# A change to a kernel

A Trainium2 kernel in raw Bass. Each change is traced through the code before it is run; then its result is given, and at the end why.

## The inputs

From the reference program:

~~~python
kernel_name = 'mk_sandwich_d2_jaxref_r8_a190e8'
~~~

The reference program's inputs, by name, type and shape:

~~~text
L0_attn_x: float32 [4, 1024, 128]
L0_attn_norm_w: float32 [128]
L0_attn_norm_b: float32 [128]
L0_attn_qkv_w: float32 [384, 128]
L0_attn_qkv_b: float32 [384]
L0_attn_proj_w: float32 [128, 128]
L0_attn_proj_b: float32 [128]
L0_ffn_w_up: float32 [512, 128]
L0_ffn_w_down: float32 [128, 512]
L1_attn_Wq: float32 [128, 128]
L1_attn_bq: float32 [128]
L1_attn_Wk: float32 [128, 128]
L1_attn_bk: float32 [128]
L1_attn_Wv: float32 [128, 128]
L1_attn_bv: float32 [128]
L1_attn_Wo: float32 [128, 128]
L1_attn_bo: float32 [128]
L1_ffn_Wg: float32 [128, 24]
L1_ffn_W1: float32 [24, 128, 512]
L1_ffn_b1: float32 [24, 512]
L1_ffn_W2: float32 [24, 512, 128]
L1_ffn_b2: float32 [24, 128]
L1_ffn_ln_hid_w: float32 [4, 512]
L1_ffn_ln_hid_b: float32 [4, 512]
L1_ffn_ln_out_w: float32 [128]
L1_ffn_ln_out_b: float32 [128]
~~~

## The kernel

This version passes the check below. Parts that the changes do not touch are left out, as marked.

~~~python
from contextlib import ExitStack
import numpy as np
import concourse.bass as bass
from concourse import mybir
F32 = mybir.dt.float32
BF16 = mybir.dt.bfloat16
I32 = mybir.dt.int32
ALU = mybir.AluOpType
ACT = mybir.ActivationFunctionType
AX = mybir.AxisListType
P = 128
B, L, D = 4, 1024, 128
T = B * L // P
TB = L // P
FF = 512
FC = FF // P
CH = 512
# ... lines 18 to 20 left out
HEADS, HD = 16, 8
NQ = HEADS // 4
class Chain:
    def __init__(self, engine, sem):
        self.engine, self.sem, self.n = engine, sem, 0
    def mark(self, op):
        op.then_inc(self.sem, 1)
        self.n += 1
        return op
    def wait(self):
        self.engine.wait_ge(self.sem, self.n)
    def run(self, op):
        self.mark(op)
        self.wait()
# ... lines 35 to 38 left out
def finish_stats(nc, chain, st, mean, vn, t1, t2, n=D):
# ... lines 40 to 45 left out
def clear_semaphores(pool, R):
    for s in R.pop("used", ()):
        pool.sem_clear(s)
# ... lines 49 to 52 left out
    for _ in range(3):
# ... lines 54 to 58 left out
        sb = lambda n, s, d=F32: ctx.enter_context(nc.sbuf_tensor(n, s, d))
        pb = lambda n: ctx.enter_context(nc.psum_tensor(n, [P, 512], F32))
        used = []
        sem = lambda n: used.append(ctx.enter_context(nc.semaphore(n))) or used[-1]
        X, ident, ones = R["X"], R["ident"], R["ones"]
# ... lines 64 to 69 left out
        rows = sb("a_rows", [1, 3, P])
        rows2 = sb("a_rows2", [1, 2, P])
        bvf = sb("a_bvf", [P, 1])
        st = sb("a_st", [P, T, 6])
# ... lines 74 to 85 left out
        pT = [pb("a_pt0"), pb("a_pt1")]
        pG, pR, pS, pM = pb("a_pg"), pb("a_pr"), pb("a_ps"), pb("a_pm")
# ... lines 88 to 96 left out
        r_mm, r_done, b_read = sem("r_mm"), sem("r_done"), sem("b_read")
        t1_mm, t1_done, s_mm, nm_done, exp_done, w_done = (sem(n) for n in (
            "t1_mm", "t1_done", "s_mm", "nm_done", "exp_done", "w_done"))
        m_mm, m_done, n_mm, n_done = sem("m_mm"), sem("m_done"), sem("n_mm"), sem("n_done")
        o_mm, o_read, abs_done, abs_mm = sem("o_mm"), sem("o_read"), sem("abs_done"), sem("abs_mm")
        r_ready, ln_done, nmr_done, y_done = sem("r_ready"), sem("ln_done"), sem("nmr_done"), sem("y_done")
        vs, ps = sem("a_vec"), sem("a_pool")
        block = ctx.enter_context(nc.Block())
        @block.sync
        def _(sp):
            for b in range(B):
                sp.dma_start(X[:, b * TB:(b + 1) * TB, :],
                             A["x"][b * L:(b + 1) * L, :].rearrange("(t p) d -> p t d", p=P)).then_inc(x_in[b], 16)
# ... lines 110 to 148 left out
        def _(pool):
            nc.gpsimd.memset(R["c_eps"], EPS).then_inc(ones_done, 1)
            nc.gpsimd.memset(R["c_eps2"], EPS * EPS).then_inc(ones_done, 1)
            nc.gpsimd.memset(R["c_ln_eps"], LN_EPS).then_inc(ones_done, 1)
            nc.gpsimd.memset(ones[:], 1.0).then_inc(ones_done, 1)
            nc.gpsimd.memset(Z[:, :, D:D + 1], 1.0).then_inc(ones_done, 1)
            nc.gpsimd.memset(ident[:], 0.0).then_inc(ps, 1)
            pool.wait_ge(ps, 1)
            nc.gpsimd.affine_select(out=ident[:], in_=ident[:], compare_op=ALU.not_equal, fill=1.0,
                                    base=0, pattern=[[-1, P]], channel_multiplier=1).then_inc(ident_done, 1)
            for b in range(B):
                pool.wait_ge(r_ready, b + 1)
                for t in range(b * TB, (b + 1) * TB):
                    y = nc.gpsimd.tensor_scalar(Y[:, t, :], X[:, t, :], mean[:, t:t + 1], r1[:, t:t + 1],
                                                ALU.subtract, ALU.mult)
                y.then_inc(ln_done, 1)
            for b in range(B - 1):
                tb = slice(b * TB, (b + 1) * TB)
                pool.wait_ge(y_done, b + 1)
                nc.gpsimd.tensor_tensor(X[:, tb, :], X[:, tb, :], Y[:, tb, :], ALU.add).then_inc(ps, 1)
            pool.wait_ge(ps, B)
# ... lines 170 to 367 left out
def feed_forward(nc, R, A):
    with ExitStack() as ctx:
        sb = lambda n, s, d=F32: ctx.enter_context(nc.sbuf_tensor(n, s, d))
        pb = lambda n: ctx.enter_context(nc.psum_tensor(n, [P, 512], F32))
        used = []
        sem = lambda n: used.append(ctx.enter_context(nc.semaphore(n))) or used[-1]
        X, ident, ones = R["X"], R["ident"], R["ones"]
        Z = sb("f_z", [P, T, D])
        ZT = sb("f_zt", [P, B * L])
        H = sb("f_h", [P, 2, FC, CH])
        SQ = sb("f_sq", [P, 3, FC, CH])
        O = sb("f_o", [P, T, D])
        st = sb("f_st", [P, T, 6])
        mean, v128, r1, r2, t1, t2, ssq, mean2, q1, q2, nmr = (sb(f"f_s{i}", [P, T]) for i in range(11))
        PARTS = (slice(0, 3 * TB), slice(3 * TB, T))
        pT = [pb("f_pt0"), pb("f_pt1")]
# ... lines 384 to 388 left out
        up_mm, h_done, sq_done, down_mm, o_read = (sem(n) for n in (
            "up_mm", "h_done", "sq_done", "down_mm", "o_read"))
# ... lines 391 to 393 left out
        vs, ps = sem("f_vec"), sem("f_pool")
        block = ctx.enter_context(nc.Block())
# ... lines 396 to 433 left out
        def _(pool):
            clear_semaphores(pool, R)
            for k in range(NCH):
                pool.wait_ge(sq_done, FC * (k + 1))
                nc.gpsimd.tensor_tensor(SQ[:, k % 3, 0:2, :], SQ[:, k % 3, 0:2, :], SQ[:, k % 3, 2:4, :], ALU.add
                                        ).then_inc(ps, 1)
                pool.wait_ge(ps, k + 1)
                nc.gpsimd.tensor_tensor(SQ[:, k % 3, 0, :], SQ[:, k % 3, 0, :], SQ[:, k % 3, 1, :], ALU.add
                                        ).then_inc(sqs_done, 1)
            pool.wait_ge(u2_done, 1)
            nc.gpsimd.tensor_tensor(X[:, 2 * TB:3 * TB, :], X[:, 2 * TB:3 * TB, :], Z[:, 2 * TB:3 * TB, :], ALU.add
                                    ).then_inc(ps, 1)
            for b in range(2):
                tb = slice(b * TB, (b + 1) * TB)
                pool.wait_ge(u_done, b + 1)
                nc.gpsimd.tensor_tensor(X[:, tb, :], X[:, tb, :], Z[:, tb, :], ALU.add).then_inc(ps, 1)
            pool.wait_ge(ps, NCH + 3)
# ... lines 451 to 527 left out
        def _(pe):
# ... lines 529 to 544 left out
            def down(k):
# ... lines 546 to 548 left out
                for j in range(4):
                    for f in range(FC):
                        last = mm(pD[k % 2][:, j * P:(j + 1) * P], H[:, k % 2, f, j * P:(j + 1) * P],
                                  R["down_t"][:, f * P:(f + 1) * P], start=f == 0, stop=f == FC - 1)
                last.then_inc(down_mm, 1)
            def sums(k):
# ... lines 555 to 557 left out
                for j in range(4):
                    last = mm(pQ[k % 2][:, j:j + 1], SQ[:, k % 3, 0, j * P:(j + 1) * P], ones[:, 0:1],
# ... lines 560 to 576 left out
SCALE = float(HD) ** -0.5
MAX_SHIFT = 20.0
SPLIT_Q = (0, 0, 0, 1, 1, 2)
SPLIT_K = (0, 1, 2, 0, 1, 0)
RUNS = ((0, 3), (3, 2), (5, 1))
ROW_SHIFT = 8 * len(SPLIT_Q)
ROWS_QK = ROW_SHIFT + 3
def load_queries(queue, S, Q, b, c, ts, sem):
    for a in range(2):
        src = S["q"][b, a, :, :, ts].rearrange("g (r n h) t -> (g r) n h t", n=NQ, h=2)[:, c, :, :]
        queue.dma_start(Q[64 * a:64 * a + ROW_SHIFT, :, :], src).then_inc(sem, 16)
def load_keys(queue, S, K, b, c, sem):
    for a in range(2):
        for g, count in RUNS:
            src = S["k"][b, a, 0:count, :, :].rearrange("s (r n h) t -> (s r) n h t", n=NQ, h=2)[:, c, :, :]
            queue.dma_start(K[64 * a + 8 * g:64 * a + 8 * (g + count), :, :], src).then_inc(sem, 16)
def load_shifts(queue, S, Q, b, c, ts, sem):
    for a in range(2):
        queue.dma_start(Q[64 * a + ROW_SHIFT:64 * a + ROWS_QK, :, :], S["sh"][b, :, 8 * a + 2 * c:8 * a + 2 * c + 2, ts]
                        ).then_inc(sem, 16)
DMAS_Q = 2
DMAS_K = 2 * len(RUNS)
UNITS = B * NQ
def second_projections(nc, R, A, S):
    with ExitStack() as ctx:
        sb = lambda n, s, d=F32: ctx.enter_context(nc.sbuf_tensor(n, s, d))
        pb = lambda n: ctx.enter_context(nc.psum_tensor(n, [P, 512], F32))
        used = []
        sem = lambda n: used.append(ctx.enter_context(nc.semaphore(n))) or used[-1]
        X, ident = R["X"], R["ident"]
        Z = sb("b_z", [P, T, D])
        ZT = sb("b_zt", [P, B * L])
        wab = sb("b_wab", [P, 4, P])
        wv = sb("b_wv", [P, P])
        bab = sb("b_bab", [P, 4])
        bv = sb("b_bv", [P, P])
        cs = sb("b_cs", [P, 2, L])
        blk = sb("b_blk", [P, HEADS], BF16)
        ta, tb_, q, r = (sb(f"b_{n}", [P, 2, CH]) for n in ("ta", "tb", "q", "r"))
# ... lines 616 to 624 stand in the diff
        mean, v128, r1, t1, t2 = (sb(f"b_s{i}", [P, T]) for i in range(5))
        pT = [pb("b_pt0"), pb("b_pt1")]
        pA = [pb("b_pa0"), pb("b_pa1")]
# ... lines 628 to 639 stand in the diff
        block = ctx.enter_context(nc.Block())
        @block.sync
        def _(sp):
            for dst, src in ((wab, "w_ab"), (wv, "wv1_t"), (bab, "b_ab"), (cs, "cos_sin"), (blk, "head_sum")):
                sp.dma_start(dst[:], A[src]).then_inc(w_in, 16)
            sp.dma_start(bv[:], A["bv1"].partition_broadcast(P)).then_inc(w_in, 16)
# ... lines 646 to 652 stand in the diff
                sp.wait_ge(mid_done, i + 1)
                for a in range(2):
                    rows = slice(64 * a, 64 * a + 64)
                    if w == 0:
                        for run, (g, count) in enumerate(RUNS):
                            sp.dma_start(S["q"][b, a, g:g + count, :, ts].rearrange("g p t -> p g t"),
                                         parts[rows, slot(i), run:run + 1, ts].broadcast_to([64, count, CH])
                                         ).then_inc(part_out[slot(i)], 16)
                    else:
                        sp.dma_start(S["k"][b, a, :, :, ts].rearrange("s p t -> p s t"), parts[rows, slot(i), :, ts]
# ... lines 663 to 677 stand in the diff
                tb = slice(b * TB, (b + 1) * TB)
                act.wait_ge(var_done, b + 1)
                nc.scalar.activation(r1[:, tb], v128[:, tb], ACT.Sqrt, bias=R["c_eps"],
                                     scale=1.0 / D).then_inc(std_done, 1)
            def zt(k):
# ... lines 683 to 690 stand in the diff
                nc.scalar.copy(N2[:, w, k * CH:(k + 1) * CH], pN[32 * w:32 * w + HEADS, :]).then_inc(n_read, 1)
            def mid(i):
                act.wait_ge(r_done, i + 1)
                nc.scalar.copy(part(i, 1), r[:, i % 2, :]).then_inc(mid_done, 1)
# ... lines 695 to 721 left out
        def _(pool):
            clear_semaphores(pool, R)
            nc.gpsimd.memset(pad[:], 0.0).then_inc(pad_done, 1)
            def last_part(i):
                pool.wait_ge(mid_done, i + 1)
                nc.gpsimd.tensor_tensor(part(i, 2), r[:, i % 2, :], part(i, 1),
                                        ALU.subtract).then_inc(lo_done, 1)
            for i in range(2 * NCH):
                pool.wait_ge(ab_read, 2 * i + 2)
                if i >= 2:
                    pool.wait_ge(sq_done, i - 1)
                    pool.wait_ge(r_done, i - 1)
                nc.gpsimd.tensor_tensor(q[:, i % 2, :], ta[:, i % 2, :], tb_[:, i % 2, :], ALU.add).then_inc(q_done, 1)
                if i >= 2:
                    last_part(i - 2)
            last_part(2 * NCH - 2)
            last_part(2 * NCH - 1)
        @block.vector
        def _(v):
# ... lines 741 to 755 left out
            def rotate(i):
# ... lines 757 to 763 left out
                nc.vector.scalar_tensor_tensor(tb_[:, i % 2, :], pB[i % 2][:], bab[:, 2 * w + 1:2 * w + 2],
                                               cs[:, 1, t0:t0 + CH], ALU.add, ALU.mult).then_inc(ab_read, 1)
            def value(k):
                v.wait_ge(v_mm, k + 1)
                nc.vector.tensor_tensor(
# ... lines 769 to 771 left out
                    ALU.add).then_inc(v_read, 1)
            def remainder(i):
                v.wait_ge(hi_done, i + 1)
                if i >= 2:
                    v.wait_ge(mid_done, i - 1)
                    v.wait_ge(lo_done, i - 1)
                nc.vector.tensor_tensor(r[:, i % 2, :], q[:, i % 2, :], part(i, 0),
                                        ALU.subtract).then_inc(r_done, 1)
# ... lines 780 to 793 stand in the diff
            rotate(0)
            value(0)
            for i in range(2 * NCH):
# ... lines 797 to 803 left out
                remainder(i)
                if i % 4 == 1 and b < B:
# ... lines 806 to 818 stand in the diff
        def _(pe):
            mm = nc.tensor.matmul
# ... lines 821 to 827 left out
            def norms(i):
                q0 = 32 * (i % 2)
                if i >= 2:
                    pe.wait_ge(n_read, i - 1)
                pe.wait_ge(sq_done, i + 1)
# ... lines 833 to 835 left out
            for k in range(NCH):
                pe.wait_ge(zt_done, k + 1)
                for w in range(2):
# ... lines 839 to 844 left out
                    if w == 0:
                        if k >= 1:
                            pe.wait_ge(v_read, k)
                        for j in range(4):
                            last = mm(pV[:, j * P:(j + 1) * P], ZT[:, (4 * k + j) * P:(4 * k + j + 1) * P], wv[:],
                                      start=True, stop=True)
                        last.then_inc(v_mm, 1)
# ... lines 852 to 856 left out
            norms(2 * NCH - 1)
            pe.wait_ge(n_read, 2 * NCH)
# ... lines 859 to 938 stand in the diff
NX = 4
TH = TB // 2
LATE = ((6, 0, 0), (8, 1, 0), (22, 2, 1), (25, 3, 1))
RING = 3
# ... lines 943 to 951 left out
BUFFER = {slot: n % RING for n, slot in enumerate(SLOTS)}
GR = 4
GT = T // GR
NE = 24
CAP = -(-2 * GT * P // NE)
ROWS = 96
EB = 4
NB = NE // EB
TPB = 3
NT = NB * TPB
NXS = 4
FLIGHT = 4
EARLY = 6
# ... lines 965 to 978 left out
def gather(nc, R, k, dst, rows, idx, op=ALU.bypass):
    if k >= FLIGHT:
        landed(nc.gpsimd, R, k - FLIGHT)
    nc.gpsimd.indirect_dma_start(dst, None, rows, bass.IndirectOffsetOnAxis(ap=idx, axis=0),
                                 compute_op=op).then_inc(R["landed"][k % FLIGHT], 16)
# ... lines 984 to 988 left out
class Room:
    def __init__(self, *parts):
        self.parts, self.used = parts, [0] * len(parts)
    def take(self, *shape, dtype=F32):
        n = int(np.prod(shape))
        words = n if dtype in (F32, I32) else n // 2
        k = next(i for i, ap in enumerate(self.parts) if self.used[i] + words <= ap.shape[-1])
        flat = self.parts[k][:, self.used[k]:self.used[k] + words]
        self.used[k] += words
        if dtype != F32:
            flat = flat.bitcast(dtype)
        names = "abcd"[:len(shape)]
        return flat.rearrange("p (" + " ".join(names) + ") -> p " + " ".join(names), **dict(zip(names, shape)))
class Routes:
    def __init__(self, room, buffers):
        self.HOT = [room.take(2 * GT, ROWS) for _ in range(buffers)]
        self.PAY = [room.take(2 * GT, 3, NE) for _ in range(buffers)]
        self.LP = room.take(2 * GT, 2, NE)
        self.M = room.take(2 * GT, 2, NE, dtype=BF16)
        self.PF = room.take(2, GT + 1, 2 * NE, dtype=BF16)
        self.p2, self.valid, self.sl, self.row, self.low, self.base, self.g = (room.take(2 * GT, 2) for _ in range(7))
        self.zs, self.gs = room.take(2 * GT), room.take(2 * GT)
        self.VAL = room.take(2 * GT, 2, 3)
        self.tok_i, self.tok = room.take(2 * GT, dtype=I32), room.take(2 * GT)
        self.pos_i, self.pos = room.take(ROWS, dtype=I32), room.take(ROWS)
        self.MAP = room.take(3, NB, EB)[0:ROWS]
        self.Mt = self.M.rearrange("p (h i) k e -> p h i (k e)", h=2)
# ... lines 1016 to 1028 left out
    def __init__(self, nc, v, c, R, W, pair):
        self.nc, self.v, self.c, self.R, self.W, self.pair = nc, v, c, R, W, pair
        flat = lambda ap: ap.rearrange("p h b r k -> p (h b r) k")[:, 2 * GT * pair:2 * GT * (pair + 1)]
        self.EX, self.eidx, self.quarter, self.take = (flat(R["EX"]), flat(R["eidx"]), flat(R["quarter"]),
                                                       R["take"][:, 2 * GT * pair:2 * GT * (pair + 1), :])
# ... lines 1034 to 1097 left out
        nc, R, MAP = self.nc, self.R, self.W.MAP
# ... lines 1099 to 1107 left out
        nc, R = self.nc, self.R
# ... lines 1109 to 1118 left out
    last = mm(o[:, NE:2 * NE], R["onesb"], W.PF[:, h % 2, GT, 0:NE], start=False, stop=True)
# ... lines 1120 to 1124 left out
        last = nc.tensor.matmul(bank[0:ROWS, 0:3 * NE], W.HOT[h % n][:, m, :], W.PAY[h % n][:, m, :, :].rearrange("p q e -> p (q e)"),
                                start=m == 0, stop=m == 2 * GT - 1)
# ... lines 1127 to 1131 left out
        last = nc.tensor.matmul(bank[ROWS:P, j * 3 * NB:(j + 1) * 3 * NB], R["ident"][0:ROWS, 32 * j:32 * j + 32],
                                W.MAP[:, :, :, EB - 1], start=True, stop=True)
    last.then_inc(R["last_mm"], 1)
def late_products(nc, pe, R, OT, k, i, bank):
# ... lines 1136 to 1139 left out
    for j in range(TH):
        if i % 2 == 0:
            last = nc.tensor.transpose(bank[:, j * P:(j + 1) * P], (R["O"], None, R["SO"])[i][:, j, :], R["ident"][:])
        if i == 1:
            last = nc.tensor.matmul(bank[:, j * P:(j + 1) * P], OT[:, j * P:(j + 1) * P], R["wo"][:], start=True, stop=True)
        if i == 3:
            last = nc.tensor.matmul(bank[:, j * NE:(j + 1) * NE], OT[:, j * P:(j + 1) * P], R["wg"][:], start=True, stop=True)
    last.then_inc(R["late_mm"], 1)
class LateChain:
    def __init__(self, nc, v, c, R, OT, banks):
        self.nc, self.v, self.c, self.R, self.OT, self.banks = nc, v, c, R, OT, banks
        self.st, self.top, self.ix, self.low, self.LG = (R[n] for n in ("l_st", "l_top", "l_ix", "l_low", "l_lg"))
        self.mean, self.v128, self.r1, self.t1, self.t2 = R["l_small"]
    def read(self, p, i):
        nc, R = self.nc, self.R
# ... lines 1155 to 1177 left out
    def output_normed(self):
        SO = self.R["SO"]
# ... lines 1180 to 1184 left out
        x = self.R["X"][:, self.tiles(p), :]
# ... lines 1186 to 1192 left out
    def choices(self, p):
        nc, c, R = self.nc, self.c, self.R
# ... lines 1195 to 1209 left out
        last = nc.vector.tensor_copy(R["quarter"][:, hs, b, :, :], grouped(self.low[:]))
        if b < B - 1:
            c.run(last)
        else:
            last.then_inc(R["ex_ready"], 1)
            self.v.wait_ge(R["ex_ready"], p // B + 1)
def second_scores(nc, R, A, S):
# ... lines 1217 to 1224 stand in the diff
        rec = sb("s_rec", [P, 4, 4])
        OT = sb("s_ot", [P, CH])
        wsum = sb("s_wsum", [P, NE])
        iota_i = sb("s_iota", [P, NE], I32)
        O, W1, W2 = R["O"], R["W1"], R["W2"]
        room = Room(W2[:, EARLY:NE].rearrange("p e c d -> p (e c d)"))
        W = Routes(room, 2)
        bf, bd = room.take(FF + D), room.take(FF + D)
        bsum = room.take(1)
        pS = [ctx.enter_context(nc.psum_tensor(f"s_ps{i}", [P, 2 * CH], F32)) for i in range(RING)]
        acc = [ctx.enter_context(nc.psum_tensor(f"s_acc{i}", [P, CH], F32)) for i in range(2)]
# ... lines 1236 to 1247 stand in the diff
        def over_halves(engine, half):
            half(0, True)
            with engine.Fori(1, UNROLLED) as k:
                half(k, False)
            for k in range(UNROLLED, HB):
# ... lines 1253 to 1273 stand in the diff
                    sp.dma_start(bf, A["b12"]).then_inc(b_in, 16)
                    sp.dma_start(R["lnh"][:], A["ln_hid"]).then_inc(R["ln_in"], 16)
                    sp.dma_start(W1[:], A["w1"].rearrange("e d f -> d e f")).then_inc(R["w_in"], 16)
                    w2(slice(0, EARLY))
                if n % NQ == NQ - 1 and n >= 2 * NQ - 1:
                    token_rows(sp, R, n // NQ - 1)
            sp.wait_ge(split_done, 6)
            sp.wait_ge(R["rows_done"], 2)
# ... lines 1282 to 1292 stand in the diff
                        act.wait_ge(scores, k * (2 * G) + (2 * g + pair + 1))
                        if pair == 0 and (g >= 4 or not first):
                            act.wait_ge(av_done, k * G + (g - 3))
                        nc.scalar.activation(E[g % 4][:, 2 * pair:2 * pair + 2, :],
                                             pS[BUFFER["score", 2 * g + pair]][:].rearrange("p (a s) -> p a s", a=2),
                                             ACT.Exp, scale=SCALE).then_inc(exp_done, 1)
            half(0, True)
            with act.Fori(1, UNROLLED) as k:
                half(k, False)
            exponents(nc, act, R, 0)
            with act.Fori(UNROLLED, HB) as k:
                half(k, False)
        @block.gpsimd
        def _(pool):
# ... lines 1307 to 1314 left out
            pool.wait_ge(c_done, 2)
            nc.gpsimd.tensor_copy(R["iota"], iota_i[:]).then_inc(c_done, 1)
# ... lines 1317 to 1322 stand in the diff
                nc.gpsimd.affine_select(out=I3[:], in_=I3[:], compare_op=ALU.not_equal, fill=1.0, base=-32 * q,
                                        pattern=[[-1, NE]], channel_multiplier=1).then_inc(one_done, 1)
# ... lines 1325 to 1327 left out
            nc.gpsimd.tensor_tensor(bd, bf, BS[:], ALU.subtract).then_inc(split_done, 1)
# ... lines 1329 to 1332 left out
            nc.gpsimd.tensor_tensor(bd[64:P, :], bd[64:P, :], BS[64:P, :], ALU.subtract).then_inc(split_done, 1)
# ... lines 1334 to 1344 left out
        @block.vector
        def _(v):
# ... lines 1347 to 1352 stand in the diff
                nc.vector.tensor_copy(V4[n % 2][:, :, :, 0:HD],
                                      R["V"][:, n // NQ % B * NQ + n % NQ, :, :].rearrange("p t (h e) -> p t h e", h=4)
# ... lines 1355 to 1426 left out
        def _(pe):
# ... lines 1428 to 1440 left out
                if what == "late":
                    pe.wait_ge(R["late_read"], k * NX + (i + 1 - NX))
# ... lines 1443 to 1450 stand in the diff
                    rows = slice(64 * a, 64 * a + ROWS_QK)
                    last = nc.tensor.matmul(pS[BUFFER["score", 2 * g + pair]][:, a * CH:(a + 1) * CH],
                                            K[c % 2][rows, pair, j * P:(j + 1) * P],
                                            Q[c % 2][rows, pair, :], start=True, stop=True)
                last.then_inc(scores, 1)
            def av(k, first, g):
                c, hu, j = g // TB, g // TB, g % TB
                if j == 0:
                    pe.wait_ge(v_staged, k * NQ + (c + 1))
# ... lines 1460 to 1462 left out
                for h in range(4):
                    last = nc.tensor.matmul(acc[hu % 2][32 * h:32 * h + 32, :], V4[c % 2][:, j, h, :],
                                            E[g % 4][:, h, :], start=j == 0, stop=j == TB - 1)
                last.then_inc(av_done, 1)
            def transposes(k, first, hu):
                pe.wait_ge(acc_read, k * HU + (hu + 1))
                for t in range(4):
                    last = nc.tensor.transpose(output_bank(hu % HU)[:, t * P:(t + 1) * P],
# ... lines 1471 to 1501 left out
            def half(k, first):
                unrolled = isinstance(k, int) and k >= UNROLLED
                for g in range(G):
# ... lines 1505 to 1514 left out
                    for step, i, halves in LATE:
                        if g == step and not first:
                            pe.wait_ge(o_done, k * HU + halves)
                            buffer_free(k, first, ("late", i))
# ... lines 1519 to 1524 stand in the diff
            transposes(HB - 1, False, HU - 1)
def token_rows(sp, R, p):
# ... lines 1527 to 1530 left out
    sp.dma_start(R["x_rows"][t:t + TH].rearrange("t p d -> p t d"), R["X"][:, t:t + TH, :]).then_inc(R["x_saved"], 16)
def expert_layers(nc, R, A, DR):
    with ExitStack() as ctx:
        sb = lambda n, s, d=F32: ctx.enter_context(nc.sbuf_tensor(n, s, d))
        pb = lambda n: ctx.enter_context(nc.psum_tensor(n, [P, 512], F32))
        sem = lambda n: ctx.enter_context(nc.semaphore(n))
# ... lines 1537 to 1546 stand in the diff
        GA = quarters[0:NGA]
        places = [q.rearrange("p (t d) -> p t d", d=D) for q in quarters]
        base = lambda h, half, i: places[(0 if h == GR - 1 else NGA) + 2 * i + half]
        YN, XO = (lambda h, half: base(h, half, 0)), (lambda h, half: base(h, half, 1))
        spare = X[:].rearrange("p t d -> p (t d)")
# ... lines 1552 to 1554 left out
        OT = space.take(CH)
# ... lines 1556 to 1573 left out
        vs = sem("e_vec")
        block = ctx.enter_context(nc.Block())
# ... lines 1576 to 1582 left out
        def _(sp):
# ... lines 1584 to 2029 left out
def build(nc, A, out):
    with ExitStack() as ctx:
        sb = lambda n, s, d=F32: ctx.enter_context(nc.sbuf_tensor(n, s, d))
        consts = sb("consts", [P, 8])
        R = {
            "X": sb("x_res", [P, T, D]), "ident": sb("ident", [P, P]), "ones": sb("ones", [P, P]),
            "c_eps": consts[:, 0:1], "c_eps2": consts[:, 1:2], "c_ln_eps": consts[:, 2:3],
        }
        with nc.sbuf_tensor("up_t", [P, FF], F32) as R["up_t"], nc.sbuf_tensor("down_t", [P, FF], F32) as R["down_t"]:
            first_attention(nc, R, A)
            feed_forward(nc, R, A)
        flag = sb("flag", [1, 8], I32)
        R["flag"] = flag[0:1, 0:1]
        R["V"] = sb("v_all", [P, UNITS, TB, 32])
# ... lines 2044 to 2051 stand in the diff
        R["landed"] = [ctx.enter_context(nc.semaphore(f"landed{i}")) for i in range(FLIGHT)]
        R["W1"], R["W2"] = sb("w_1", [P, NE, FF]), sb("w_2", [P, NE, FC, D])
        R["x_tokens"] = [nc.dram_tensor(f"x_tokens{i}", (T // 2, P, D), F32, kind="Internal").ap() for i in range(2)]
# ... lines 2055 to 2060 left out
        R["take"], R["lnh"] = sb("take", [P, T, 2], I32), sb("ln_hid", [P, 2, GR, FC])
# ... lines 2062 to 2069 left out
        DR = {"out": out,
              "h": [nc.dram_tensor(f"h_rows{h}", (NT, P, FF), F32, kind="Internal").ap() for h in range(GR)],
              "y": [nc.dram_tensor(f"y_rows{h}", (NE, ROWS, D), F32, kind="Internal").ap() for h in range(GR)]}
        second_scores(nc, R, A, S)
        expert_layers(nc, R, A, DR)
def layout(inputs):
# ... lines 2076 to 2078 left out
    got = {
# ... lines 2080 to 2088 left out
    a2, dim, n, pair = np.meshgrid(range(2), range(8), range(4), range(2), indexing="ij")
    head = (4 * n + 2 * pair + a2).ravel()
# ... lines 2091 to 2094 left out
    got["w_ab"] = f(np.stack([a["L1_attn_" + w][r].T for w, _, r in order], axis=1))
    got["b_ab"] = f(np.stack([a["L1_attn_" + c][r] for _, c, r in order], axis=1))
    inv = (np.float32(1) / np.power(np.float32(10000), np.arange(0, HD, 2, dtype=np.float32) / np.float32(HD)))
    angle = np.outer(np.arange(L, dtype=np.float32), inv).astype(np.float32)
# ... lines 2099 to 2105 stand in the diff
    got["bo"] = f(a["L1_attn_bo"])
    got["w_gate"] = f(a["L1_ffn_Wg"])
    got["w1"] = f(a["L1_ffn_W1"])
    got["w2"] = f(a["L1_ffn_W2"])
# ... lines 2110 to 2116 left out
def kernel(**inputs):
# ... lines 2118 to 2121 left out
    A = {k: nc.dram_tensor(f"in_{k}", z.shape, mybir.dt.from_np(z.dtype), kind="ExternalInput").ap()
# ... lines 2123 to 2127 left out
~~~

## The check

Each version is built for the chip and then run in the instruction-level simulator with its race detector on. The run must end, and the outputs must be finite and agree with the reference within bounds. A version can fail by a data race, a semaphore race, a deadlock, NaN or inf, wrong values, a read of memory that it has not written, or a refusal by the build. The simulator fills memory that was never written with NaN and refuses most reads of bytes that still belong to an earlier tile. The race detector takes semaphore waits and drains, with what follows from them, as order. Queue order serves between TensorE's matmuls and transposes, except in the row-tile case below; on another engine it does not order a compute instruction's write after an earlier compute instruction's read, whatever the distance. It also counts as data races, when nothing orders them, two engines on one PSUM bank and 32-partition quadrant, reads included; two matmuls from different row tiles of one tiling mode into one bank and quadrant; and two Pool instructions in which different Q7 cores both read or both write the same 16 partitions, the cores being counted from each operand's start partition. A wait on an engine's compute instruction covers its earlier compute instructions. Most reads of SBUF or PSUM bytes last written under another tensor's name are refused, padding included.

## Change 1, to the kernel above

~~~diff
--- before.py
+++ after.py
@@ -616,9 +616,8 @@
         sq = sb("b_sq", [P, 2, CH], BF16)
         parts = sb("b_parts", [P, 4, 3, L], BF16)
         N2 = sb("b_n2", [HEADS, 2, B * L])
-        m2 = sb("b_m2", [HEADS, L])
         sh = sb("b_sh", [HEADS, B, L], BF16)
-        kmax, mmax = sb("b_kmax", [HEADS, B]), sb("b_mmax", [HEADS, B])
+        top = sb("b_top", [HEADS, 2, B])
         ok = sb("b_ok", [HEADS, 2])
         pad = sb("b_pad", [HEADS, L], BF16)
         st = sb("b_st", [P, T, 6])
@@ -628,12 +627,12 @@
         pB = [pb("b_pb0"), pb("b_pb1")]
         pN, pV = pb("b_pn"), pb("b_pv")
         (w_in, var_done, std_done, z_done, zt_mm, zt_done, ab_mm, ab_read, q_done, hi_done, r_done, mid_done,
-         lo_done, sq_done, n_mm, n_read, v_mm, v_read, m2_done, sh_done, m_done, pad_done, sh_out,
+         lo_done, sq_done, n_mm, n_read, v_mm, v_read, kmax_done, sh_done, pad_done,
          ok_done, ok_mm) = (sem("b_" + n) for n in (
              "w_in", "var_done", "std_done", "z_done", "zt_mm", "zt_done", "ab_mm", "ab_read", "q_done", "hi_done",
-             "r_done", "mid_done", "lo_done", "sq_done", "n_mm", "n_read", "v_mm", "v_read", "m2_done", "sh_done",
-             "m_done", "pad_done", "sh_out", "ok_done", "ok_mm"))
-        part_out = [sem(f"b_part_out{i}") for i in range(4)]
+             "r_done", "mid_done", "lo_done", "sq_done", "n_mm", "n_read", "v_mm", "v_read", "kmax_done", "sh_done",
+             "pad_done", "ok_done", "ok_mm"))
+        part_out, shift_out, pad_out = R["part_out"], R["shift_out"], R["pad_out"]
         vs = sem("b_vec")
         slot = lambda i: 2 * (i // 4 % 2) + i % 2
         part = lambda i, n: parts[:, slot(i), n, (i // 2 % 2) * CH:(i // 2 % 2 + 1) * CH]
@@ -646,7 +645,16 @@
             sp.wait_ge(pad_done, 1)
             for b in range(B):
                 for s in range(1, 3):
-                    sp.dma_start(S["sh"][b, s], pad[:]).then_inc(sh_out, 16)
+                    sp.dma_start(S["sh"][b, s], pad[:]).then_inc(pad_out, 16)
+            for i in range(2):
+                for a in range(2):
+                    sp.dma_start(R["K"][i][64 * a + ROW_SHIFT:64 * a + ROWS_QK, :, :],
+                                 A["minus_ones"].rearrange("s (h t) -> s h t", h=2)).then_inc(R["ones_in"], 16)
+            def first_unit(c):
+                for i in range(2):
+                    sp.wait_ge(part_out[i], 2 * 16 * (6, 2)[i])
+                load_queries(sp, S, R["Q"][c], 0, c, slice(0, CH), R["qk_in"][c])
+                load_keys(sp, S, R["K"][c], 0, c, R["qk_in"][c])
             def parts_row(i):
                 b, w, ts = i // 4, i % 2, slice(i // 2 % 2 * CH, (i // 2 % 2 + 1) * CH)
                 sp.wait_ge(lo_done, i + 1)
@@ -663,15 +671,14 @@
                                      ).then_inc(part_out[slot(i)], 16)
             def shift_row(b):
                 sp.wait_ge(sh_done, b + 1)
-                sp.dma_start(S["sh"][b, 0], sh[:, b, :]).then_inc(sh_out, 16)
+                sp.dma_start(S["sh"][b, 0], sh[:, b, :]).then_inc(shift_out[b], 16)
             for i in range(2 * NCH):
                 parts_row(i)
                 if i % 4 == 3 and i >= 7:
                     shift_row(i // 4 - 1)
+                if i in (8, 10):
+                    first_unit(i // 2 - 4)
             shift_row(B - 1)
-            sp.wait_ge(sh_out, B * 3 * 16)
-            for i in range(4):
-                sp.wait_ge(part_out[i], B // 2 * 2 * 16 * (6, 2)[i % 2])
         @block.scalar
         def _(act):
             def std(b):
@@ -683,8 +690,9 @@
                 act.wait_ge(zt_mm, k + 1)
                 nc.scalar.copy(ZT[:, k * CH:(k + 1) * CH], pT[k % 2][:]).then_inc(zt_done, 1)
             def shift(b):
-                act.wait_ge(m2_done, b + 1)
-                nc.scalar.activation(m2[:], m2[:], ACT.Sqrt).then_inc(m_done, 1)
+                act.wait_ge(kmax_done, b + 1)
+                nc.scalar.activation(sh[:, b, :], N2[:, 0, b * L:(b + 1) * L], ACT.Sqrt,
+                                     scale=top[:, 1, b:b + 1]).then_inc(sh_done, 1)
             def norms(i):
                 k, w = i // 2, i % 2
                 act.wait_ge(n_mm, i + 1)
@@ -780,14 +788,8 @@
             def bounds(b):
                 tb = slice(b * L, (b + 1) * L)
                 v.wait_ge(n_read, 4 * b + 4)
-                c.run(nc.vector.tensor_reduce(kmax[:, b:b + 1], N2[:, 1, tb], AX.X, ALU.max))
-                if b >= 1:
-                    v.wait_ge(sh_done, b)
-                nc.vector.tensor_scalar(m2[:], N2[:, 0, tb], kmax[:, b:b + 1], None, ALU.mult).then_inc(m2_done, 1)
-            def shifts(b):
-                v.wait_ge(m_done, b + 1)
-                c.mark(nc.vector.tensor_reduce(mmax[:, b:b + 1], m2[:], AX.X, ALU.max))
-                nc.vector.tensor_scalar(sh[:, b, :], m2[:], -1.0, None, ALU.mult).then_inc(sh_done, 1)
+                nc.vector.tensor_reduce(top[:, 1, b:b + 1], N2[:, 1, tb], AX.X, ALU.max).then_inc(kmax_done, 1)
+                c.mark(nc.vector.tensor_reduce(top[:, 0, b:b + 1], N2[:, 0, tb], AX.X, ALU.max))
             stats(0)
             normed(0)
             v.wait_ge(w_in, 6 * 16)
@@ -806,13 +808,12 @@
                     normed(b)
                 if i % 4 == 2 and i >= 6:
                     bounds(i // 4 - 1)
-                if i % 4 == 3 and i >= 7:
-                    shifts(i // 4 - 1)
             bounds(B - 1)
-            shifts(B - 1)
+            v.wait_ge(kmax_done, B)
             c.wait()
-            c.run(nc.vector.tensor_reduce(ok[:, 0:1], mmax[:], AX.X, ALU.max))
-            nc.vector.tensor_scalar(ok[:, 1:2], ok[:, 0:1], MAX_SHIFT / SCALE, None, ALU.is_le).then_inc(ok_done, 1)
+            c.run(nc.vector.tensor_tensor(top[:, 0, :], top[:, 0, :], top[:, 1, :], ALU.mult))
+            c.run(nc.vector.tensor_reduce(ok[:, 0:1], top[:, 0, :], AX.X, ALU.max))
+            nc.vector.tensor_scalar(ok[:, 1:2], ok[:, 0:1], (MAX_SHIFT / SCALE) ** 2, None, ALU.is_le).then_inc(ok_done, 1)
             v.wait_ge(ok_mm, 1)
             c.run(nc.vector.tensor_scalar(R["flag"], pN[0:1, 0:1], HEADS - 0.5, None, ALU.is_lt))
         @block.tensor
@@ -859,80 +860,85 @@
             pe.wait_ge(ok_done, 1)
             mm(pN[0:1, 0:1], ok[:, 1:2], R["ones"][0:HEADS, 0:1], start=True, stop=True).then_inc(ok_mm, 1)
         R["used"] = used
-def exact_maxima(nc, R, S):
-    with ExitStack() as ctx:
-        sb = lambda n, s, d=F32: ctx.enter_context(nc.sbuf_tensor(n, s, d))
-        sem = lambda n: ctx.enter_context(nc.semaphore(n))
-        Q, K = sb("m_q", [P, 2, L], BF16), sb("m_k", [P, 2, L], BF16)
-        mt = sb("m_mt", [P, TB, 4])
-        neg, rest = sb("m_neg", [4, L]), sb("m_rest", [4, L])
-        parts = sb("m_parts", [4, 3, L], BF16)
-        pS = [ctx.enter_context(nc.psum_tensor(f"m_ps{i}", [P, 1024], F32)) for i in range(2)]
-        pT = ctx.enter_context(nc.psum_tensor("m_pt", [P, 1024], F32))
-        qk_in, s_mm, max_done, t_mm, parts_done, shift_out, vs = (sem("m_" + n) for n in (
-            "qk_in", "s_mm", "max_done", "t_mm", "parts_done", "shift_out", "vec"))
-        block = ctx.enter_context(nc.Block())
-        NS = TB * 4
-        @block.gpsimd
-        def _(pool):
-            clear_semaphores(pool, R)
-        @block.sync
-        def _(sp):
-            slow = sp.value_load(R["flag"], min_val=0, max_val=1)
-            with sp.If(slow > 0):
-                for u in range(UNITS):
-                    b, n = u // NQ, u % NQ
-                    load_queries(sp, S, Q, b, n, slice(0, L), qk_in)
-                    load_keys(sp, S, K, b, n, qk_in)
-                    sp.wait_ge(parts_done, u + 1)
-                    for h in range(4):
-                        head = 8 * (h % 2) + 2 * n + h // 2
-                        sp.dma_start(S["sh"][b, :, head:head + 1, :].rearrange("s o t -> o s t"), parts[h:h + 1, :, :]
-                                     ).then_inc(shift_out, 16)
-                    sp.wait_ge(shift_out, 64 * (u + 1))
-        @block.vector
-        def _(v):
-            slow = v.value_load(R["flag"], min_val=0, max_val=1)
-            with v.If(slow > 0):
-                with v.Fori(0, UNITS) as n:
-                    for i in range(NS):
-                        v.wait_ge(s_mm, n * NS + (i + 1))
-                        nc.vector.tensor_reduce(mt[:, i // 4, i % 4:i % 4 + 1], pS[i % 2][:], AX.X,
-                                                ALU.max, negate=True).then_inc(max_done, 1)
-                    v.wait_ge(t_mm, n + 1)
-                    nc.vector.tensor_copy(neg[:], pT[0:4, :]).then_inc(vs, 1)
-                    v.wait_ge(vs, n * 5 + 1)
-                    nc.vector.tensor_copy(parts[:, 0, :], neg[:]).then_inc(vs, 1)
-                    v.wait_ge(vs, n * 5 + 2)
-                    nc.vector.tensor_tensor(rest[:], neg[:], parts[:, 0, :], ALU.subtract).then_inc(vs, 1)
-                    v.wait_ge(vs, n * 5 + 3)
-                    nc.vector.tensor_copy(parts[:, 1, :], rest[:]).then_inc(vs, 1)
-                    v.wait_ge(vs, n * 5 + 4)
-                    nc.vector.tensor_tensor(rest[:], rest[:], parts[:, 1, :], ALU.subtract).then_inc(vs, 1)
-                    v.wait_ge(vs, n * 5 + 5)
-                    nc.vector.tensor_copy(parts[:, 2, :], rest[:]).then_inc(parts_done, 1)
-                    v.wait_ge(parts_done, n + 1)
-        @block.tensor
-        def _(pe):
-            slow = pe.value_load(R["flag"], min_val=0, max_val=1)
-            with pe.If(slow > 0):
-                with pe.Fori(0, UNITS) as n:
-                    pe.wait_ge(qk_in, n * (16 * (DMAS_Q + DMAS_K)) + 16 * (DMAS_Q + DMAS_K))
-                    for i in range(NS):
-                        st, h = i // 4, i % 4
-                        pair, a = h // 2, h % 2
-                        rows = slice(64 * a, 64 * a + ROW_SHIFT)
-                        if i >= 2:
-                            pe.wait_ge(max_done, n * NS + (i - 1))
-                        for half in range(2):
-                            last = nc.tensor.matmul(pS[i % 2][:, half * CH:(half + 1) * CH],
-                                                    Q[rows, pair, st * P:(st + 1) * P],
-                                                    K[rows, pair, half * CH:(half + 1) * CH], start=True, stop=True)
-                        last.then_inc(s_mm, 1)
-                    pe.wait_ge(max_done, n * NS + NS)
-                    for st in range(TB):
-                        last = nc.tensor.transpose(pT[0:4, st * P:(st + 1) * P], mt[:, st, :], R["ident"][:])
-                    last.then_inc(t_mm, 1)
+class ExactMaxima:
+    def __init__(self, nc, R, S, room, banks, sem, again):
+        self.nc, self.R, self.S, self.again = nc, R, S, again
+        self.NS = TB * 4
+        self.Q, self.K = room.take(2, L, dtype=BF16), room.take(2, L, dtype=BF16)
+        self.mt = room.take(TB, 4)
+        self.top, self.rest = room.take(L)[0:4], room.take(L)[0:4]
+        self.parts = room.take(3, L, dtype=BF16)[0:4]
+        self.pS, self.pT = banks[0:2], banks[2]
+        self.qk_in, self.s_mm, self.max_done, self.t_mm, self.parts_done, self.shift_out, self.vs = (
+            sem("m_" + n) for n in ("qk_in", "s_mm", "max_done", "t_mm", "parts_done", "shift_out", "vec"))
+    def sync(self, sp):
+        nc, R, S = self.nc, self.R, self.S
+        slow = sp.value_load(R["flag"], min_val=0, max_val=1)
+        with sp.If(slow > 0):
+            for i in range(4):
+                sp.wait_ge(R["part_out"][i], B // 2 * 2 * 16 * (6, 2)[i % 2])
+            for b in range(B):
+                sp.wait_ge(R["shift_out"][b], 16)
+            for u in range(UNITS):
+                b, n = u // NQ, u % NQ
+                load_queries(sp, S, self.Q, b, n, slice(0, L), self.qk_in)
+                load_keys(sp, S, self.K, b, n, self.qk_in)
+                sp.wait_ge(self.parts_done, u + 1)
+                for h in range(4):
+                    head = 8 * (h % 2) + 2 * n + h // 2
+                    sp.dma_start(S["sh"][b, :, head:head + 1, :].rearrange("s o t -> o s t"), self.parts[h:h + 1, :, :]
+                                 ).then_inc(self.shift_out, 16)
+                sp.wait_ge(self.shift_out, 64 * (u + 1))
+            for c in range(2):
+                sp.wait_ge(R["qk_in"][c], 16 * (DMAS_Q + DMAS_K + 2))
+                load_shifts(sp, S, R["Q"][c], 0, c, slice(0, CH), self.again)
+    def vector(self, v):
+        nc, R, NS = self.nc, self.R, self.NS
+        mt, top, rest, parts, vs = self.mt, self.top, self.rest, self.parts, self.vs
+        slow = v.value_load(R["flag"], min_val=0, max_val=1)
+        with v.If(slow > 0):
+            with v.Fori(0, UNITS) as n:
+                for i in range(NS):
+                    v.wait_ge(self.s_mm, n * NS + (i + 1))
+                    nc.vector.tensor_reduce(mt[:, i // 4, i % 4:i % 4 + 1], self.pS[i % 2][:], AX.X,
+                                            ALU.max).then_inc(self.max_done, 1)
+                v.wait_ge(self.t_mm, n + 1)
+                nc.vector.tensor_copy(top, self.pT[0:4, :]).then_inc(vs, 1)
+                v.wait_ge(vs, n * 5 + 1)
+                nc.vector.tensor_copy(parts[:, 0, :], top).then_inc(vs, 1)
+                v.wait_ge(vs, n * 5 + 2)
+                nc.vector.tensor_tensor(rest, top, parts[:, 0, :], ALU.subtract).then_inc(vs, 1)
+                v.wait_ge(vs, n * 5 + 3)
+                nc.vector.tensor_copy(parts[:, 1, :], rest).then_inc(vs, 1)
+                v.wait_ge(vs, n * 5 + 4)
+                nc.vector.tensor_tensor(rest, rest, parts[:, 1, :], ALU.subtract).then_inc(vs, 1)
+                v.wait_ge(vs, n * 5 + 5)
+                nc.vector.tensor_copy(parts[:, 2, :], rest).then_inc(self.parts_done, 1)
+                v.wait_ge(self.parts_done, n + 1)
+    def tensor(self, pe):
+        nc, R, NS = self.nc, self.R, self.NS
+        Q, K, pS = self.Q, self.K, self.pS
+        slow = pe.value_load(R["flag"], min_val=0, max_val=1)
+        with pe.If(slow > 0):
+            with pe.Fori(0, UNITS) as n:
+                pe.wait_ge(self.qk_in, n * (16 * (DMAS_Q + DMAS_K)) + 16 * (DMAS_Q + DMAS_K))
+                for i in range(NS):
+                    st, h = i // 4, i % 4
+                    pair, a = h // 2, h % 2
+                    rows = slice(64 * a, 64 * a + ROW_SHIFT)
+                    if i >= 2:
+                        pe.wait_ge(self.max_done, n * NS + (i - 1))
+                    for half in range(2):
+                        last = nc.tensor.matmul(pS[i % 2][:, half * CH:(half + 1) * CH],
+                                                Q[rows, pair, st * P:(st + 1) * P],
+                                                K[rows, pair, half * CH:(half + 1) * CH], start=True, stop=True)
+                    last.then_inc(self.s_mm, 1)
+                pe.wait_ge(self.max_done, n * NS + NS)
+                for st in range(TB):
+                    last = nc.tensor.transpose(self.pT[0:4, st * P:(st + 1) * P], self.mt[:, st, :], R["ident"][:])
+                last.then_inc(self.t_mm, 1)
+            pe.wait_ge(self.parts_done, UNITS)
+            pe.wait_ge(self.again, 2 * 2 * 16)
 HB = 2 * B
 HU = NQ
 G = HU * TB
@@ -1217,8 +1223,7 @@
     with ExitStack() as ctx:
         sb = lambda n, s, d=F32: ctx.enter_context(nc.sbuf_tensor(n, s, d))
         sem = lambda n: ctx.enter_context(nc.semaphore(n))
-        Q = [sb(f"s_q{i}", [P, 2, CH], BF16) for i in range(2)]
-        K = [sb(f"s_k{i}", [P, 2, L], BF16) for i in range(2)]
+        Q, K, qk_in = R["Q"], R["K"], R["qk_in"]
         V4 = [sb(f"s_v{i}", [P, TB, 4, 32]) for i in range(2)]
         E = [sb(f"s_e{i}", [P, 4, CH]) for i in range(4)]
         AS = [sb(f"s_as{i}", [P, CH]) for i in range(2)]
@@ -1236,12 +1241,12 @@
         output_bank = lambda hu: pS[BUFFER["output", hu]][:, 0:CH]
         route_bank = lambda hu: pS[BUFFER["output", hu]][:, CH:2 * CH]
         late_bank = lambda i: pS[BUFFER["late", i]][:, 0:CH]
-        qk_in = [sem(f"qk_in{i}") for i in range(2)]
         scores, exp_done, av_done, v_staged, acc_read, tr_mm, o_done, rec_done = (sem("s_" + n) for n in (
             "scores", "exp_done", "av_done", "v_staged", "acc_read", "tr_mm", "o_done", "rec_done"))
         v_zero, c_done, w_in, b_in, b_done, one_done, split_done = (sem("s_" + n) for n in (
             "v_zero", "c_done", "w_in", "b_in", "b_done", "one_done", "split_done"))
-        vs, ones_in = sem("s_vec"), sem("s_ones_in")
+        vs, again = sem("s_vec"), sem("s_again")
+        exact = ExactMaxima(nc, R, S, Room(*(e[:].rearrange("p a s -> p (a s)") for e in E)), pS, sem, again)
         block = ctx.enter_context(nc.Block())
         UNROLLED = 5
         LOAD = 16 * (DMAS_Q + DMAS_K + 2)
@@ -1253,21 +1258,30 @@
                 half(k, False)
         @block.sync
         def _(sp):
+            def stored(b):
+                for i in range(2):
+                    sp.wait_ge(R["part_out"][2 * (b % 2) + i], (b // 2 + 1) * 2 * 16 * (6, 2)[i])
+                sp.wait_ge(R["shift_out"][b], 16)
             def load(k, c):
                 half, b = k // B, k % B
                 ts = slice(half * CH, (half + 1) * CH)
-                load_queries(sp, S, Q[c % 2], b, c, ts, qk_in[c % 2])
+                if half == 0 and c == 0:
+                    stored(b)
+                if k or c >= 2:
+                    load_queries(sp, S, Q[c % 2], b, c, ts, qk_in[c % 2])
                 load_shifts(sp, S, Q[c % 2], b, c, ts, qk_in[c % 2])
-                if k or c:
+                if k or c >= 2:
                     load_keys(sp, S, K[c % 2], b, c, qk_in[c % 2])
             def w2(es):
                 sp.dma_start(W2[:, es].rearrange("p e c d -> p (e c) d"),
                              A["w2"][es].rearrange("e (c p) d -> p (e c) d", p=P)).then_inc(R["w2_in"], 16)
+            sp.wait_ge(R["pad_out"], B * 2 * 16)
             for n in range(HB * NQ):
                 if n >= 2:
                     sp.wait_ge(scores, 2 * TB * (n - 1))
                 load(n // NQ, n % NQ)
                 if n == 1:
+                    exact.sync(sp)
                     sp.dma_start(R["wo"][:], A["wo_t"]).then_inc(w_in, 16)
                     sp.dma_start(R["bo"][:], A["bo"].partition_broadcast(P)).then_inc(w_in, 16)
                     sp.dma_start(R["wg"][:], A["w_gate"]).then_inc(w_in, 16)
@@ -1282,11 +1296,6 @@
             w2(slice(EARLY, NE))
         @block.scalar
         def _(act):
-            load_keys(act, S, K[0], 0, 0, qk_in[0])
-            for i in range(2):
-                for a in range(2):
-                    act.dma_start(K[i][64 * a + ROW_SHIFT:64 * a + ROWS_QK, :, :],
-                                  A["ones_row"].rearrange("s (h t) -> s h t", h=2)).then_inc(ones_in, 16)
             def half(k, first):
                 for g in range(G):
                     for pair in range(2):
@@ -1317,6 +1326,7 @@
             nc.gpsimd.affine_select(out=R["before"], in_=R["onesb"], compare_op=ALU.is_gt, fill=0.0,
                                     base=0, pattern=[[1, P]], channel_multiplier=-1).then_inc(c_done, 1)
             token_numbers(nc, pool, R, W, 0)
+            clear_semaphores(pool, R)
             nc.gpsimd.memset(I3[:], 0.0).then_inc(one_done, 1)
             for q in range(3):
                 pool.wait_ge(one_done, q + 1)
@@ -1347,6 +1357,7 @@
             c = Chain(v, vs)
             chain = LateChain(nc, v, c, R, OT[:], [late_bank(i) for i in range(NX)])
             choice = Choice(nc, v, c, R, W, 0)
+            exact.vector(v)
             v.wait_ge(v_zero, 4)
             v.wait_ge(c_done, 4)
             def stage(n):
@@ -1443,8 +1454,8 @@
             def score(k, first, g, pair):
                 c, j = g // TB, g % TB
                 if j == 0 and pair == 0:
-                    if first and c < 2:
-                        pe.wait_ge(ones_in, 16 * 4)
+                    if first and c == 0:
+                        pe.wait_ge(R["ones_in"], 16 * 4)
                     pe.wait_ge(qk_in[c % 2], k * (2 * LOAD) + LOAD * (c // 2 + 1))
                 buffer_free(k, first, ("score", 2 * g + pair))
                 for a in range(2):
@@ -1519,6 +1530,7 @@
                             late_products(nc, pe, R, OT, k, i, late_bank(i))
                     if first and g == G - 1:
                         pe.wait_ge(w_in, 48)
+            exact.tensor(pe)
             over_halves(pe, half)
             av(HB - 1, False, G - 2)
             av(HB - 1, False, G - 1)
@@ -1537,10 +1549,11 @@
         X, ident, W1, W2 = R["X"], R["ident"], R["W1"], R["W2"]
         IDX, G128, G96, take, BS, I3, lnh = R["IDX"], R["G128"], R["G96"], R["take"], R["BS"], R["I3"], R["lnh"]
         XS = R["XS"]
-        XT = [sb(f"e_xt{i}", [P, TPB * P]) for i in range(2)]
+        kept = Room(R["qk"][:])
+        XT = [kept.take(TPB * P) for i in range(2)]
+        HT = [kept.take(TPB * P) for c in range(FC)]
+        YS = [kept.take(EB, D)[0:ROWS], sb("e_ys1", [ROWS, EB, D])]
         HS = sb("e_hs", [P, NT, FF])
-        HT = [sb(f"e_ht{c}", [P, TPB * P]) for c in range(FC)]
-        YS = [sb(f"e_ys{i}", [ROWS, EB, D]) for i in range(2)]
         YA = sb("e_ya", [P, GT, 2, D])
         values = R["V"][:].rearrange("p n t e -> p (n t e)")
         quarters = [values[:, i * FF:(i + 1) * FF] for i in range(B * TB * D // FF)]
@@ -2044,8 +2057,14 @@
         S = {n: nc.dram_tensor(f"parts_{n}", (B, 2, count, P // 2, L), BF16, kind="Internal").ap()
              for n, count in (("q", len(SPLIT_Q)), ("k", 3))}
         S["sh"] = nc.dram_tensor("shifts", (B, 3, HEADS, L), BF16, kind="Internal").ap()
+        R["qk"] = sb("qk", [P, 3 * L])
+        kept = Room(R["qk"][:])
+        R["K"], R["Q"] = ([kept.take(2, n, dtype=BF16) for i in range(2)] for n in (L, CH))
+        for n in ("ones_in", "pad_out"):
+            R[n] = ctx.enter_context(nc.semaphore("b_" + n))
+        for n, count in (("qk_in", 2), ("part_out", 4), ("shift_out", B)):
+            R[n] = [ctx.enter_context(nc.semaphore(f"b_{n}{i}")) for i in range(count)]
         second_projections(nc, R, A, S)
-        exact_maxima(nc, R, S)
         R["w_in"] = ctx.enter_context(nc.semaphore("experts_in"))
         for n in SIGNALS:
             R[n] = ctx.enter_context(nc.semaphore("x_" + n))
@@ -2099,7 +2118,7 @@
     sign = np.where(dim < 4, -1, 1).astype(np.float32)[:, None]
     got["cos_sin"] = f(np.stack([np.cos(angle)[:, dim % 4].T, sign * np.sin(angle)[:, dim % 4].T], axis=1))
     got["head_sum"] = ((8 * a2 + 2 * n + pair).reshape(P, 1) == np.arange(HEADS)).astype(mybir.dt.np(BF16))
-    got["ones_row"] = np.ones((3, 2 * L), mybir.dt.np(BF16))
+    got["minus_ones"] = np.full((3, 2 * L), -1, mybir.dt.np(BF16))
     got["wv1_t"] = f(a["L1_attn_Wv"].T)
     got["bv1"] = f(a["L1_attn_bv"])
     got["wo_t"] = f(a["L1_attn_Wo"].T)
~~~

### Trace

1. Hunks in order.
 - b_m2, b_kmax and b_mmax become `top` [16,2,4]. The semaphores m2_done, m_done and sh_out go, kmax_done comes, part_out moves into R, and shift_out and pad_out come there.
 - SP in projections: pads on pad_out, minus_ones into R["K"], `first_unit` after i = 8 and 10, and `shift_row` on shift_out[b]. The closing waits on sh_out and part_out are gone.
 - ACT `shift` is one Sqrt with a tensor scale. Vector `bounds` makes two maxima, and the flag now tests a square.
 - The exact_maxima block becomes a class whose room lies in E and whose banks are pS.
 - second_scores takes Q, K and qk_in from R, adds `stored(b)`, and clears the b_ semaphores on Pool.
 - The expert layers put XT, HT and YS[0] in R["qk"].
 - build adds `qk` [128,3072] and the new semaphores. layout supplies minus_ones.

2. Shift arithmetic. Old: -sqrt(q²·kmax), stored negated, against ones. New: +sqrt(top1·N2q), against rows of -1. The product is the same. The flag was max(m) <= S; it is now max q²·max k² <= S², per head and batch, which is equivalent. ACT's `shift(b)` waits kmax_done >= b+1. That increment sits on the reduce after `v.wait_ge(n_read, 4 * b + 4)`, so N2 and top are both written. At the end `v.wait_ge(kmax_done, B)` and `c.wait()` cover both halves of top.

3. Room for `qk`: K takes 2·1024 words and Q takes 2·512, 3072 in all, which equals 3·L. Expert: XT 768, HT 1536 and YS 512 make 2816, which fits. All of it carries the one name `qk`.

4. Room over E, 2048 words per part: Q and K fill E0. mt (32) and top (1024) go to E1. rest would make 2080, so it goes to E2. parts (1536) goes to E3. It fits. pT[0:4] has 1024 columns in pS[2], two banks, and each transpose writes 128 columns.

5. Can `first_unit` meet its wait with the wrong increments? Slot 0 gets 96 from each of i = 0 and 2, then more from i = 8. The wait is 192, placed after parts_row(8) was issued. parts_row(8) waits lo_done 9, so slot 0 had been rewritten by then. That rewrite needs the old reads landed. The rewrite's wait on part_out is in left-out lines. If it waits for 192, the i = 8 increments come after 192. Slot 1 at i = 8 has only i = 1 and 3, 64 exactly. Nothing printed contradicts this.

6. qk_in count: queries 2, keys 6, shifts 2, times 16, gives 160 = LOAD. For units 0 and 1 queries and keys come from first_unit and only shifts from `load`. `if k or c >= 2` skips exactly those. The first scores wait for 160, so rows 0–47 and 48–50 of each half are written; ones_in >= 64 covers the -1 rows of both K buffers.

7. Slow path: SP at n == 1 waits qk_in[c] 160, then reloads shifts on `again` (64). PE waits parts_done 16 and again 64 before any score, so that order closes. PE issues no score before `exact.tensor(pe)`, so the banks are free.

8. Semaphore clearing: `used` holds b_ semaphores only, and the long-lived ones are outside it. Whether s_ semaphores share numbers with b_ ones depends on the allocator. feed_forward clears the preceding stage's semaphores while its own are live, the same arrangement. No fault is shown.

9. Removed waits. Before, SP ended projections with `sp.wait_ge(sh_out, B * 3 * 16)` and all four part_out. Those also meant that every DMA reading b_sh and b_parts had landed before the tensors were freed. Now SP ends on `shift_row(B - 1)`, which reads sh[:, 3, :], with no wait. Who orders that read before the next writer?

10. Addresses, taking the allocations as a stack, measured from the end of qk. b_z 16384, b_zt 16384, wab 2048, wv 512, bab about 32, bv 512, cs 8192, blk 32, ta to r 16384 and sq 2048 put parts near 62528–87104. N2 runs to 119872, and sh to 128064. In the next stage W1 and W2 take 0–98304. The names in left-out lines follow, then V4 8192, E 32768 and about 6.3 KiB more. From about 208 KiB less roughly 46112 persistent, the left-out names have at most about 21 KiB. So E starts between about 106.5K and 127.7K and spans 32768 bytes. Every choice overlaps sh (119872–128064) on partitions 0–15.

11. Who writes E first? On the fast path ACT's exp at k = 0, g = 0 to 3, after `scores`. PE's score needs qk_in 160, whose last part follows SP's `stored(0)`: part_out[0], part_out[1] and shift_out[0]. On the fast path shift_out[3] is awaited only in stored(3), at n = 12. On the fast path nothing printed orders shift_row(3)'s read of sh before the exps that fill E during k = 0. The Trainium skill's page on DMA says that DMAs on one queue are not ordered by it, and names the completion semaphore as the order to rely on. A drain of SP, the engine that issued this DMA, is not such a completion wait.

12. Does the end of the Block cover it? It can order the engines. That it waits for outstanding DMAs is not shown, and the old code spelled those waits out. pad is safer: SP waits pad_out before its loads, so E follows it. For parts, the Routes room (61440–98304) overlaps, but HOT and PAY seem to be used for pair 0 only after k = 3, behind stored(3). Their lines are left out.

13. Weighing. Values, counts and space hold. The riskiest access is E's first write over b_sh while shift_row(3), and for some placements shift_row(1) and shift_row(2), may still be reading. It holds on any schedule unless the Block's end waits for DMAs. The forecast is a data race there, with a pass remaining possible if block exit orders outstanding DMAs.

Verdict before the run: it fails with a data race (chance of passing: 45 in 100).

### Result

The version failed with a data race.

~~~text
RaceCondition: Single-core race (core 0)
WRITE(s_v0) without proper synchronization with prior op READ(b_sh) that updates b_shift_out0 to 16, but this WRITE only waited on b_shift_out0 >= 0. The prior op is SDMA packets on HWDGE queue of SP (qSPDynamicHW) engines 0,1,2,3,4,5,6,7,8,9,10,11,12,13,14,15 (#54 on engine 0).
Prior Instruction I-1706 :  SP DMACopy wait:S[b_sh_done]>=1 out=[dt.bfloat16@shifts_set:[[1024, 16], [1, 1024]]] in=[dt.bfloat16@b_sh_set:[[4096, 16], [1, 1024]]] queue=qSPDynamicHW mode=Copy oob_is_err=True cce_op=AluOpType.bypass single_packet=False ant_dge_precooked=True  update:S[b_shift_out0]+=16
Current Instruction I-4058 :  PL Memset out=[dt.float32@s_v0_set:[[1024, 128], [1, 1024]]] mode=Const constant=0  update:S[s_v_zero]++1
~~~

## Trying a fix

Step 9 found it: SP ends projections with DMA reads pending. I-1706 is `shift_row(0)` reading b_sh, counted on b_shift_out0 to 16; I-4058, Pool's s_v0 memset, waited for 0. Waits before the Block's end cover every later writer, left-out ones included.

~~~diff
--- before.py
+++ after.py
@@ -680,4 +680,9 @@
                     first_unit(i // 2 - 4)
             shift_row(B - 1)
+            sp.wait_ge(pad_out, B * 2 * 16)
+            for b in range(B):
+                sp.wait_ge(shift_out[b], 16)
+            for i in range(4):
+                sp.wait_ge(part_out[i], B // 2 * 2 * 16 * (6, 2)[i % 2])
         @block.scalar
         def _(act):
~~~

The totals are 128 for pad_out, 16 for each shift_out, and 384 or 128 for part_out by slot parity. SP has issued every counted DMA before these waits, so no deadlock follows. The Block's end carries them to Pool and the other engines. The early loads, the merged slow path and the lasting buffers stay. The later waits pass on standing counts. What remains is a fault hidden later, in the cleared semaphores or the expert buffers inside qk, which seems the lesser likelihood. Chance of passing: 80 in 100.

The patched version passed the check.

The run confirms that SP's waits before the Block's end order the `b_sh` reads before later writers; it does not show that the `pad_out` and `part_out` waits are needed, since no run tested them alone, and the patched version was not run on a chip. That `b_parts` and `b_pad` are exposed like `b_sh` is likewise not shown: the message names only `b_sh`, and SP already waits for `pad_out` before its loads in the next stage, as step 12 says. This cures the fault. It gives up the overlap of the last stores with the next stage, and leaves the same waits in `stored(b)` and `ExactMaxima.sync` redundant.

## Why change 1 failed

The deciding rule is in the Trainium skill's DMA page: the full completion count of a DMA's semaphore shows that the DMA is done, its read of SBUF included. For SP's DMAs, queue or block order is not completion. Before the change, the wait on `sh_out` protected the bytes of `b_sh`, and those on `part_out` protected `b_parts`. A chip has the same hazard. Whether such an early DMA would really still be reading was not run.

The trace in hindsight. Steps 9 to 11 decided it: the removed waits and the reuse of the bytes of `b_sh` were found. The overwriter was missed. Step 13 says "The riskiest access is E's first write over b_sh"; the reported write is Pool's memset of `s_v0`, which, by the message, no wait orders after the increments of `shift_out[0]`. Step 13 also names "shift_row(3)" and possibly 1 and 2; the reported read is that of `shift_row(0)`, which step 11's `stored(0)` orders before `E` but not before that memset.

The failing run settles step 12's doubt: the block's end did not order the outstanding DMA. The patched version makes SP wait before that end, which also closes the `E` hazard of step 11. Step 10 could only bound the size of the left-out names, and step 12's view of Routes and step 5's rewrite wait rested on left-out lines.

To carry over. When a change deletes a stage's closing waits on DMAs that read its SBUF tensors, list every later tensor that can reuse those bytes, early memsets on other engines included, and find for each first write what orders it after the DMA's read. For a write by a compute engine after a read by one of SP's DMAs, that is a wait on a completion semaphore, made by that engine or by one that it is ordered after.
